# A change to a kernel

A Trainium2 kernel in raw Bass. Each change is traced through the code before it is run; then its result is given, and at the end why.

## The inputs

From the reference program:

~~~python
kernel_name = 'mk_gnn_resnorm_d4_gnn_r8_d2a9d0'
~~~

The reference program's inputs, by name, type and shape:

~~~text
x: float32 [512, 512]
src: int32 [16384]
dst: int32 [16384]
edge_weight: float32 [16384]
L0_gnn_Wqkv: float32 [1536, 512]
L0_gnn_bqkv: float32 [1536]
L0_gnn_Wo: float32 [512, 512]
L0_gnn_bo: float32 [512]
L0_gnn_W1: float32 [512, 512]
L0_gnn_b1: float32 [512]
L0_gnn_g1: float32 [512]
L0_gnn_beta1: float32 [512]
L0_gnn_g2: float32 [512]
L0_gnn_beta2: float32 [512]
L1_gnn_wc: float32 [512, 512]
L1_gnn_wn: float32 [512, 512]
L1_gnn_bias: float32 [512]
L2_gnn_Wq: float32 [512, 512]
L2_gnn_bq: float32 [512]
L2_gnn_Wk: float32 [512, 512]
L2_gnn_bk: float32 [512]
L2_gnn_Wv: float32 [512, 512]
L2_gnn_bv: float32 [512]
L2_gnn_Wo: float32 [512, 512]
L2_gnn_bo: float32 [512]
L2_gnn_W1: float32 [512, 1024]
L2_gnn_b1: float32 [1024]
L2_gnn_W2: float32 [1024, 512]
L2_gnn_b2: float32 [512]
L2_gnn_g1: float32 [512]
L2_gnn_be1: float32 [512]
L2_gnn_g2: float32 [512]
L2_gnn_be2: float32 [512]
L3_gnn_W: float32 [512, 1024]
L3_gnn_b: float32 [512]
~~~

## The kernel

This version passes the check below. Parts that the changes do not touch are left out, as marked.

~~~python
import concourse.bass as bass
from concourse import mybir
from contextlib import ExitStack
FP32 = mybir.dt.float32
BF16 = mybir.dt.bfloat16
FP16 = mybir.dt.float16
I32 = mybir.dt.int32
ALU = mybir.AluOpType
ACT = mybir.ActivationFunctionType
AX = mybir.AxisListType
P = 128
N = 512
D = 512
NB = N // P
H = 8
HD = D // H
# ... lines 17 to 19 left out
WIN = 32
NWIN = N // WIN
GI = 4
# ... lines 23 to 26 left out
BIT = 16.0
# ... lines 28 to 32 left out
SCALE = HD ** -0.5
R = 4
NU = 2 * NB
# ... lines 36 to 41 stand in the diff
    order = []
    def add(stage, index, engine):
        order.append(((stage,) + tuple(index), engine))
    for b in range(NB):
        add("QT", (b,), "A")
    for b in range(NB):
        add("KT", (b,), "A")
    for c, names in enumerate(beside_scatter()):
        for name in names:
            add(name[0], name[1:], "A")
        for b in range(NB):
            if c == min(b * NB + NB - 1 + AHEAD, NI - 1):
# ... lines 54 to 66 stand in the diff
        if b < NB:
            add("HT", (b,), "A")
        if b:
            add("W1", (b - 1,), "D")
    for b in range(NB + 1):
        if b:
# ... lines 73 to 78 stand in the diff
        add("SUM", (b,), "D")
    for b in range(NB + 1):
        if b < NB:
            add("X2T", (b,), "A")
        if b:
            add("V2", (b - 1,), "D")
    for b in range(NB):
        add("KT2", (b,), "A")
# ... lines 87 to 110 left out
POS = {name: k for k, (name, _) in enumerate(ORDER)}
# ... lines 112 to 119 left out
    bank_at, before, last_in, turn, held = {}, {}, {}, 0, None
# ... lines 121 to 127 left out
        before[name] = last_in.get(turn % R)
# ... lines 129 to 134 left out
def gnn_program(nc, a, out):
    ctx = ExitStack()
    with ctx:
        def sb(name, shape, dt=FP32):
            return ctx.enter_context(nc.sbuf_tensor(name, shape, dt))
        def sem(name):
            return ctx.enter_context(nc.semaphore(name))
        X = sb("X", [P, NB, D])
        HH = sb("HH", [P, NB, D])
        RB = sb("RB", [P, NB, D])
        QB = sb("QB", [P, NB, N])
        KB = sb("KB", [P, NB, N])
        VB = sb("VB", [P, NB, D])
        WA = sb("WA", [P, 4, NB, D])
        XT = WA[:, 3, :, :]
        WB = sb("WB", [P, NB, D])
        WC = sb("WC", [P, NB, D])
        A_SD = sb("A_SD", [P, NB, N])
        W_SD = sb("W_SD", [P, NB, N])
        G = sb("G", [P, E_])
        probs = G[:, :].rearrange("p (k n) -> p k n", n=N)
# ... lines 156 to 159 left out
        sT = G[:, 0:8192].rearrange("p (s h n) -> p s h n", s=4, h=H)
        top = G[:, 8192:8448]
        sum_tree = G[:, 9216:11264].rearrange("p (s h n) -> p s h n", s=2, h=4)
        share = G[:, 11264:11520]
        NADJ = HH
        FT = WA[:, 1:3, :, :].rearrange("p w f n -> p (w f) n")
# ... lines 166 to 172 stand in the diff
        ident = sb("ident", [P, P])
        ones_row = sb("ones_row", [1, P])
        eps = sb("eps", [P, 1])
        st = sb("st", [P, STAT_SLOTS, 8])
        mv = sb("mv", [P, STAT_SLOTS, 2])
        sd = sb("sd", [P, STAT_SLOTS, 1])
        rstd = sb("rstd", [P, STAT_SLOTS, 1])
# ... lines 180 to 185 stand in the diff
        base_row = sb("base_row", [1, NG + 8])
        base_i = sb("base_i", [1, NG], I32)
        packed_i = sb("packed_i", [1, NI], I32)
        window_i = sb("window_i", [1, NWIN], I32)
        wide_i = sb("wide_i", [1, 1], I32)
        row = sb("row", [1, 4 * P])
        hf = HH[:, :, :].rearrange("p b n -> p (b n)")
# ... lines 193 to 201 left out
        lo_key = hf[:, 1408:1472].bitcast(BF16)
        column_key = hf[:, 1472:1536].bitcast(BF16)
        last_weight = hf[:, 1536:1664]
        mm = hf[:, 1664:1666]
        base_bc = hf[:, 1666:1666 + NG]
        lo_i = hf[:, 1730:1858].bitcast(I32)
# ... lines 208 to 213 stand in the diff
        code_l = G[:, 4096:6144].bitcast(BF16).rearrange("p (t k) -> p t k", k=32)
        code_r = G[:, 6144:8192].bitcast(BF16).rearrange("p (t k) -> p t k", k=32)
# ... lines 216 to 229 left out
        bank_all = ctx.enter_context(nc.psum_tensor("banks", [P, 4, 512], FP32))
        bank = [bank_all[:, i, :] for i in range(4)]
# ... lines 232 to 239 left out
        ring_full = sem("ring_full")
        act_emptied = sem("act_emptied")
        dve_emptied = sem("dve_emptied")
# ... lines 243 to 276 left out
        count_built = sem("count_built")
        dve_step = sem("dve_step")
        act_step = sem("act_step")
        pool_step = sem("pool_step")
# ... lines 281 to 286 stand in the diff
        std_ready = sem("std_ready")
        h_ready = sem("h_ready")
# ... lines 289 to 291 left out
        degree_ready = sem("degree_ready")
# ... lines 293 to 305 left out
        def wait_emptied(eng, name):
            engine, count = EMPTIED[name]
            eng.wait_ge(act_emptied if engine == "A" else dve_emptied, count)
        def wait_full(eng, name):
            eng.wait_ge(ring_full, POS[name] + 1)
        def bank_of(name):
# ... lines 312 to 317 stand in the diff
                     "col", "wqk2", "wv2", "wo2", "w12a", "w12b", "w22", "w3a", "w3b"] + VECTORS_0 + VECTORS_2
        all_loads += [f"{name}_{k}" for name in ("xT", "wq0") for k in range(NB)]
# ... lines 320 to 324 left out
        def _(sp):
            def load(name, dst, src):
                sp.dma_start(dst, src).then_inc(loads[name], 16)
# ... lines 328 to 341 left out
            sp.wait_ge(bias_built, 1)
            load("x", X[:, :, :], blocks(a["x"]))
            load("wo0", WB[:, :, :], blocks(a["wo0"]))
# ... lines 345 to 351 stand in the diff
            sp.dma_start(wk2, blocks(a["wk2"])).then_inc(loads["wqk2"], 16)
            wait_full(sp, ("WO", NB - 1))
            load("wo2", WB[:, :, :], blocks(a["wo2"]))
            load("w22", w22, a["w22"].rearrange("(k p) n -> p k n", p=P))
            wait_full(sp, ("W1", NB - 1))
            load("wv2", WC[:, :, :], blocks(a["wv2"]))
            sp.wait_ge(x_ready, NB)
            for v in VECTORS_2:
# ... lines 360 to 366 stand in the diff
                sp.wait_ge(h_ready, 2 * NB + b + 1)
                sp.dma_start(out[b * P:(b + 1) * P, :], HH[:, b, :]).then_inc(out_stored, 16)
            sp.wait_ge(out_stored, 16 * NB)
        @block.gpsimd
        def _(pool):
            steps = [0]
            def link(ins):
                steps[0] += 1
                ins.then_inc(pool_step, 1)
                pool.wait_ge(pool_step, steps[0])
            link(pool.memset(ident[:, :], 0.0))
            pool.affine_select(out=ident[:, :], in_=ident[:, :], compare_op=ALU.not_equal, fill=1.0, base=0,
                               pattern=[[-1, P]], channel_multiplier=1).then_inc(consts, 1)
# ... lines 380 to 388 left out
            pool.iota(column(code_r, CODE), pattern=[[0, NT // 8], [P, 2], [0, 4]], base=0, channel_multiplier=1,
                      allow_small_or_imprecise_dtypes=True).then_inc(code_column, 1)
            pool.iota(iota_2[:, :, :], pattern=[[1, P], [0, 2]], base=0, channel_multiplier=0,
                      allow_small_or_imprecise_dtypes=True).then_inc(consts, 1)
            pool.wait_ge(consts, 1)
# ... lines 394 to 399 stand in the diff
                win = A_SD[:, :, bass.ds(base, WIN)]
                pool.tensor_tensor(win, win, cnt_g[:, q, :, :], ALU.add).then_inc(group_added, 1)
# ... lines 402 to 407 left out
            pool.memset(A_SD[:, :, :], 0.0).then_inc(zeroed, 1)
            link(pool.memset(W_SD[:, :, :], NEG))
            for b in range(NB):
                pool.affine_select(out=W_SD[:, b, :], in_=W_SD[:, b, :], compare_op=ALU.not_equal, fill=0.0,
                                   base=b * P, pattern=[[-1, N]], channel_multiplier=1).then_inc(diag_set, 1)
            pool.iota(window_i[:, :], pattern=[[WIN, NWIN]], base=0, channel_multiplier=0).then_inc(zeroed, 1)
# ... lines 414 to 416 left out
            wide = pool.value_load(wide_i[0:1, 0:1], min_val=0, max_val=1)
            with pool.If(wide < 1):
                with pool.Fori(0, NI) as i:
                    for q in range(GI):
                        base = pool.value_load(base_i[0:1, bass.ds(i * GI + q, 1)], min_val=0, max_val=N - WIN)
                        add_counts(i * GI + q, q, base)
            with pool.Else():
                with pool.Fori(0, NWIN) as w:
                    with pool.Fori(0, NI) as i:
                        for q in range(GI):
                            base = pool.value_load(window_i[0:1, bass.ds(w, 1)], min_val=0, max_val=N - WIN)
                            add_counts(w * NG + i * GI + q, q, base)
            pool.engine_nop().then_inc(count_built, 1)
            pool.wait_ge(loads["bv0"], 16)
            for b in range(NB):
                wait_emptied(pool, ("V", b))
                pool.tensor_tensor(VB[:, b, :], VB[:, b, :], vec[:, slot["bv0"], :], ALU.add).then_inc(values_ready, 1)
# ... lines 434 to 439 left out
            pool.wait_ge(row_max, H * NB)
# ... lines 441 to 456 left out
            for b in range(NB):
                pool.tensor_scalar(NADJ[:, b, :], A_DS[:, b, :], 0.0, 1.0 / H, ALU.is_equal,
                                   ALU.mult).then_inc(notadj_ready, 1)
            for u in range(NU - 1):
# ... lines 461 to 463 left out
                e, t = sT[:, u % 4, :, :], sum_tree[:, u % 2, :, :]
                link(pool.tensor_tensor(t, e[:, 0:4, :], e[:, 4:8, :], ALU.add))
# ... lines 466 to 472 stand in the diff
            for b in range(NB):
                pool.wait_ge(h_ready, NB + b + 1)
                resid(RB[:, b, :], HH[:, b, :], "b22")
# ... lines 476 to 479 left out
        def _(act):
            act.wait_ge(consts, 1)
            act.wait_ge(pads_cleared, 2)
            for code, k, value in ((code_l, CODE, 1.0), (code_l, CODE + 2, 1.0), (code_r, CODE + 1, 1.0),
                                   (code_r, CODE + 2, -CODE * BIT * BIT)):
                act.activation(code[:, :, k], ident[:, :], ACT.Copy, bias=value, scale=0.0).then_inc(code_column, 1)
            act.wait_ge(bits_ready, 1)
            act.activation(code_r[:, :, 0:CODE], bits_i[:, :, 0:CODE], ACT.Copy, bias=-BIT,
                           scale=2.0 * BIT).then_inc(code_ready, 1)
            act.wait_ge(loads["col"], 16)
            act.activation(q0s[:, 0, :], col[:, 0, :], ACT.Copy, scale=SCALE).then_inc(act_step, 1)
            act.activation(q0s[:, 1, :], col[:, 2, :], ACT.Copy, scale=SCALE).then_inc(act_step, 1)
            act.wait_ge(act_step, 2)
            def evac(name, dst, bias=None, scale=1.0, func=ACT.Identity, src=None):
                wait_full(act, name)
                src = bank_of(name)[:, :] if src is None else src(bank_of(name))
                if bias is None:
                    ins = act.activation(dst, src, ACT.Copy, scale=scale)
                else:
                    ins = act.activation(dst, src, func, bias=bias, scale=scale)
                ins.then_inc(act_emptied, 1)
            def turned(name, dst, b):
                evac(name, dst[:, :, b * P:(b + 1) * P], src=lambda t: t[:, :].rearrange("p (k n) -> p k n", k=NB))
            n_std = [0]
            def std():
                act.wait_ge(stats_ready, n_std[0] + 1)
                k = n_std[0] % STAT_SLOTS
                act.activation(sd[:, k, :], mv[:, k, 1:2], ACT.Sqrt, bias=eps[:, :]).then_inc(std_ready, 1)
                n_std[0] += 1
# ... lines 509 to 511 left out
            for r in range(4):
                act.wait_ge(codes_turned, 2 * r + 2)
                act.activation(rows_r[:, r * 1024:(r + 1) * 1024], turned_codes[1], ACT.Copy).then_inc(rows_r_ready, 1)
            for b in range(NB):
                evac(("QT", b), QB[:, b, :], bias=q0s[:, 0, b:b + 1], scale=SCALE)
            def early_hots(c):
# ... lines 518 to 520 left out
                act.activation(src_hot_of(c), src_hot_of(c), ACT.Relu, bias=1.0, scale=-1.0).then_inc(early_ready, 1)
# ... lines 522 to 526 left out
            def widen(slot_, hot_, ready, lap):
# ... lines 528 to 530 left out
                act.activation(src_wide[:, slot_, :, :, :], hot_,
                               ACT.Copy).then_inc(src_wide_ready, 1)
# ... lines 533 to 539 left out
            def take_counts(g, q):
                act.wait_ge(group_full, g + 1)
                act.wait_ge(group_added, g + 1)
                act.activation(cnt_g[:, q, :, :], group_bank[q][:, 0, :, :], ACT.Copy).then_inc(count_ready, 1)
            act.wait_ge(base_ready, 1)
            wide = act.value_load(wide_i[0:1, 0:1], min_val=0, max_val=1)
# ... lines 546 to 558 left out
            with act.Else():
# ... lines 560 to 563 left out
                with act.Fori(0, NWIN) as w:
                    with act.Fori(0, NI) as i:
                        widen(0, src_hot[:, 0, :, :, :], (src_hot_ready, w * NI + (i + 1)), None)
                        for q in range(GI):
# ... lines 568 to 590 stand in the diff
                turned(("HT", b), XT, b)
                norms_ahead(b + 1, 1)
            for _ in range(2 * NB - 3):
                std()
            for b in range(NB + 1):
                if b:
# ... lines 597 to 604 stand in the diff
                turned(("X2T", b), XT, b)
                if b == 0:
                    std()
            for b in range(NB):
                evac(("KT2", b), KB[:, b, :], bias=col[:, 3, b:b + 1])
            for b in range(NB):
                evac(("QT2", b), QB[:, b, 0:UN], bias=q0s[:, 1, b:b + 1], scale=SCALE, src=lambda t: t[:, 0:UN])
            def exp2(u):
                wait_emptied(act, ("ST", u, H // 2 - 1))
                act.activation(sT[:, u % 4, :, :], sT[:, u % 4, :, :], ACT.Exp).then_inc(soft_exp, 1)
            act.preload_act_table_set("natural_log_exp_and_others")
            def invert(u):
                act.wait_ge(soft_sum, u + 1)
                act.activation(sum_tree[:, u % 2, 3, :], sum_tree[:, u % 2, 0, :], ACT.Ln).then_inc(log_ready, 1)
                act.wait_ge(log_ready, u + 1)
                act.activation(sum_tree[:, u % 2, 3, :], sum_tree[:, u % 2, 3, :], ACT.Exp,
                               scale=-1.0).then_inc(inverse_ready, 1)
# ... lines 622 to 628 stand in the diff
                act.activation(FT[:, f, half * UN:(half + 1) * UN], src, ACT.Relu,
                               bias=col[:, 4 + f // NB, f % NB:f % NB + 1]).then_inc(
                                   act_emptied if half else side_evacuated, 1)
            for u in range(NU):
                if u == NU - 1:
                    take_out(0)
                exp2(u)
                if u < NB:
                    act.wait_ge(query_full, u + 1)
                    act.activation(QB[:, u, UN:N], bank[2 + u % 2][:, 0:UN], ACT.Identity, bias=q0s[:, 1, u:u + 1],
                                   scale=SCALE).then_inc(query_taken, 1)
# ... lines 640 to 645 left out
            for b in range(NB // 2):
                act.wait_ge(side_full, 2 + b + 1)
                act.activation(XT[:, :, b * P:(b + 1) * P], bank[b].rearrange("p (k n) -> p k n", k=NB),
                               ACT.Copy).then_inc(side_evacuated, 1)
# ... lines 650 to 669 left out
        def _(dve):
            steps = [0]
            def link(ins):
                steps[0] += 1
                ins.then_inc(dve_step, 1)
                dve.wait_ge(dve_step, steps[0])
# ... lines 676 to 798 left out
            with dve.If(wide < 1):
# ... lines 800 to 803 left out
                for c in range(NI):
                    g, more = c * GI, c + 2 < NI
                    for q in range(GI):
# ... lines 807 to 809 left out
                        if q < GI - 1 or c + 1 < NI:
                            base = window_start(word, (q + 1) % GI)
# ... lines 812 to 818 left out
            with dve.Else():
                dve.tensor_copy(dst_rel, dstT).then_inc(rebuild_step, 1)
                with dve.Fori(0, NWIN) as w:
# ... lines 822 to 824 left out
                    dve.scalar_tensor_tensor(out=in_window, in0=dst_rel, scalar=float(WIN), in1=in_window,
                                             op0=ALU.is_lt, op1=ALU.mult).then_inc(rebuild_step, 1)
# ... lines 827 to 829 left out
                    dve.tensor_tensor(window_key, window_key, in_window, ALU.mult).then_inc(rebuild_step, 1)
                    dve.wait_ge(rebuild_step, w * 6 + 5)
                    dve.tensor_scalar(column_key, window_key, 1.0, None, ALU.subtract).then_inc(rebuild_step, 1)
                    with dve.Fori(0, NI) as i:
# ... lines 834 to 839 left out
                        for q in range(GI):
                            g = w * NG + i * GI + q
# ... lines 842 to 891 stand in the diff
                ins.then_inc(dve_step, 1)
                return steps[0]
# ... lines 894 to 917 left out
            def take(name, dst, resid):
                wait_full(dve, name)
                dve.tensor_tensor(dst, bank_of(name)[:, :], resid, ALU.add).then_inc(dve_emptied, 1)
            def take_scaled(name, dst, scale, resid):
                wait_full(dve, name)
                dve.scalar_tensor_tensor(out=dst, in0=bank_of(name)[:, :], scalar=scale, in1=resid, op0=ALU.mult,
                                         op1=ALU.add).then_inc(dve_emptied, 1)
            def take_side(b):
                dve.wait_ge(side_full, b + 1)
                dve.tensor_tensor(HH[:, b, :], bank[b], RB[:, b, :], ALU.add).then_inc(side_taken, 1)
            def affine_norms(name, resids, gain, shift, first=0, end=NB, side=False):
                taken = [None] * NB
                for b in range(first, end + 1):
# ... lines 931 to 948 left out
                    if b > first:
                        scaled(HH[:, b - 1, :], HH[:, b - 1, :], shift, r, c).then_inc(h_ready, 1)
            def double_norms(name, resids, gain, shift_of):
                inner, outer = [None] * NB, [None] * NB
                for b in range(NB + 2):
# ... lines 954 to 960 left out
                    if b >= 2:
                        normed(X[:, b - 2, :], X[:, b - 2, :], q).then_inc(x_ready, 1)
# ... lines 963 to 974 left out
            def plain_norms(name, scales, dst, done):
                taken = [None] * NB
                for b in range(NB + 1):
# ... lines 978 to 984 left out
                    if b:
                        normed(dst[:, b - 1, :], HH[:, b - 1, :], r).then_inc(done, 1)
# ... lines 987 to 990 left out
            affine_norms("WO", 0, "g10", vec[:, slot["be10"], :])
            double_norms("W1", 2 * NB, "g20", lambda b: QB[:, b, :])
            for b in range(NB):
# ... lines 994 to 1005 stand in the diff
                wait_full(dve, ("ST", u, H // 2 - 1))
# ... lines 1007 to 1015 stand in the diff
                wait_emptied(dve, ("ST", u, H // 2 - 1))
            def weigh(u):
# ... lines 1018 to 1021 left out
                dve.tensor_tensor(e, e, share.rearrange("p (h n) -> p h n", h=1).broadcast_to([P, H, UN]),
                                  ALU.mult).then_inc(soft_ready, 1)
# ... lines 1024 to 1028 left out
            dve.wait_ge(soft_exp, NU)
# ... lines 1030 to 1032 left out
            dve.wait_ge(soft_sum, NU - 1)
# ... lines 1034 to 1047 left out
        def _(pe):
            def claim(name):
                if RING_BEFORE[name]:
                    wait_emptied(pe, RING_BEFORE[name])
                return bank_of(name)
            def product(name, lhs, rhs_, n_k=NB):
                t = claim(name)
                for k in range(n_k):
                    last = nc.tensor.matmul(t[:, :], lhs(k), rhs_(k), start=(k == 0), stop=(k == n_k - 1))
                last.then_inc(ring_full, 1)
            def turn(name, block_of):
                t = claim(name)
                for k in range(NB):
                    last = nc.tensor.transpose(t[:, k * P:(k + 1) * P], block_of(k), ident[:, :])
                last.then_inc(ring_full, 1)
            def cols(t, k, b):
                return t[:, k, b * P:(b + 1) * P]
# ... lines 1065 to 1151 left out
            def group(g, q, slot_, hot_):
# ... lines 1153 to 1157 left out
                for j in range(2):
                    last = nc.tensor.matmul(weights, src_wide[:, slot_, q, :, j], weight_hot[:, slot_, q, :, j],
                                            start=False, stop=(j == 1), skip_group_check=True)
                last.then_inc(group_full, 1)
            def value_pass(c):
                b, k = c // NB, c % NB
                t = claim(("V", b)) if k == 0 else bank_of(("V", b))
                last = nc.tensor.matmul(t[:, :], cols(XT, k, b), WA[:, 2, k, :], start=(k == 0), stop=(k == NB - 1))
                if k == NB - 1:
                    last.then_inc(ring_full, 1)
            for c in range(AHEAD):
                beside(c)
            wide = pe.value_load(wide_i[0:1, 0:1], min_val=0, max_val=1)
# ... lines 1171 to 1190 left out
                        hots(w * NI + (i + 1), w * NI * GI + (i + 3) * GI)
                        for q in range(GI):
                            group(w * NG + i * GI + q, q, 0, src_hot[:, 0, :, :, :])
# ... lines 1194 to 1230 stand in the diff
                    pe.wait_ge(h_ready, b + 1)
                    turn(("HT", b), lambda k: cols(HH, b, k))
                if b:
                    wait_emptied(pe, ("HT", b - 1))
                    product(("W1", b - 1), lambda k: cols(XT, k, b - 1), lambda k: WC[:, k, :])
            pe.wait_ge(loads["wcn"], 32)
            for b in range(NB + 1):
                if b:
                    wait_emptied(pe, ("X1T", b - 1))
                    product(("BETA", b - 1), lambda k: cols(XT, k, b - 1), lambda k: wcn[:, 1, k, :])
# ... lines 1241 to 1249 stand in the diff
            pe.wait_ge(loads["wv2"], 16)
            for b in range(NB + 1):
                if b < NB:
                    pe.wait_ge(x_ready, NB + b + 1)
                    turn(("X2T", b), lambda k: cols(X, b, k))
# ... lines 1255 to 1259 left out
            for b in range(NB):
                t = claim(("QT2", b))
                for k in range(NB):
                    last = nc.tensor.matmul(t[:, 0:UN], cols(wq2, k, b), XT[:, k, 0:UN], start=(k == 0),
                                            stop=(k == NB - 1))
                last.then_inc(ring_full, 1)
            def later_queries(b):
                if b >= 2:
                    pe.wait_ge(query_taken, b - 1)
                for k in range(NB):
                    last = nc.tensor.matmul(bank[2 + b % 2][:, 0:UN], cols(wq2, k, b), XT[:, k, UN:N], start=(k == 0),
                                            stop=(k == NB - 1))
                last.then_inc(query_full, 1)
            def out_of(j, half):
                return bank[2 * half + j // 2][:, j % 2 * UN:(j % 2 + 1) * UN]
            def others_out(u):
                m, half = u % NB, u // NB
# ... lines 1277 to 1281 left out
            def heads_out(u):
                m, half = u % NB, u // NB
                pe.wait_ge(soft_ready, u + 1)
                for h in range(H):
                    last = nc.tensor.matmul(out_of(h // 2, half)[h % 2 * HD:(h % 2 + 1) * HD, :],
                                            VB[:, m, h * HD:(h + 1) * HD], sT[:, u % 4, UNIT_HEADS.index(h), :],
                                            start=False, stop=(m == NB - 1), skip_group_check=True)
                    if m == NB - 1 and h % 4 == 3:
                        last.then_inc(out_full, 1)
                if m < NB - 1:
                    last.then_inc(head_done, 1)
            def scores(u):
                m, n = u % NB, slice(u // NB * UN, (u // NB + 1) * UN)
                for p in range(0, H // 2, 2):
                    pair = [claim(("ST", u, p)), claim(("ST", u, p + 1))]
                    for i in range(2):
                        for j, t in enumerate(pair):
                            h = UNIT_HEADS[2 * (p + j) + i]
                            r = slice((h % 2) * HD, (h % 2 + 1) * HD)
                            last = nc.tensor.matmul(t[:, i * UN:(i + 1) * UN], KB[r, h // 2, m * P:(m + 1) * P],
                                                    QB[r, h // 2, n], start=True, stop=True)
                            if i == 1:
# ... lines 1304 to 1310 stand in the diff
            def hidden(f, half, t):
                w1 = WC if f < NB else W_SD
                for k in range(NB):
                    last = nc.tensor.matmul(t, cols(w1, k, f % NB), XT[:, k, half * UN:(half + 1) * UN], start=(k == 0),
                                            stop=(k == NB - 1))
                last.then_inc(ring_full if half else side_full, 1)
# ... lines 1317 to 1330 left out
            side_product(1)
            for u in range(NU - 3, NU):
# ... lines 1333 to 1339 stand in the diff
                pe.wait_ge(h_ready, NB + b + 1)
                for k in range(NB):
                    last = nc.tensor.transpose(bank[b][:, k * P:(k + 1) * P], cols(HH, b, k), ident[:, :])
                last.then_inc(side_full, 1)
# ... lines 1344 to 1381 left out
    def turned(w):
        return np.ascontiguousarray(np.asarray(w).T)
# ... lines 1384 to 1404 left out
~~~

## The check

Each version is built for the chip and then run in the instruction-level simulator with its race detector on. The run must end, and the outputs must be finite and agree with the reference within bounds. A version can fail by a data race, a semaphore race, a deadlock, NaN or inf, wrong values, a read of memory that it has not written, or a refusal by the build. The simulator fills memory that was never written with NaN and refuses most reads of bytes that still belong to an earlier tile. The race detector takes semaphore waits and drains, with what follows from them, as order. Queue order serves between TensorE's matmuls and transposes, except in the row-tile case below; on another engine it does not order a compute instruction's write after an earlier compute instruction's read, whatever the distance. It also counts as data races, when nothing orders them, two engines on one PSUM bank and 32-partition quadrant, reads included; two matmuls from different row tiles of one tiling mode into one bank and quadrant; and two Pool instructions in which different Q7 cores both read or both write the same 16 partitions, the cores being counted from each operand's start partition. A wait on an engine's compute instruction covers its earlier compute instructions. Most reads of SBUF or PSUM bytes last written under another tensor's name are refused, padding included.

## Change 1, to the kernel above

~~~diff
--- before.py
+++ after.py
@@ -36,6 +36,9 @@
 UN = N // 2
 STAT_SLOTS = 4
 UNIT_HEADS = [0, 2, 1, 3, 4, 6, 5, 7]
+TURNED_BY = ["DADA", "DDAD"]
+def rows_of(u):
+    return [(u // 2 * 2 + j % 2, u % 2 * 2 + j // 2) for j in range(NB)]
 def beside_scatter():
     return [[("S", 2 * (c // NB), c % NB), ("S", 2 * (c // NB) + 1, c % NB)] for c in range(NI)]
 def ring_order():
@@ -54,13 +57,11 @@
                 add("V", (b,), "A")
     for b in range(NB):
         add("BD", (b,), "AD"[b % 2])
-    for h in range(H):
-        for b in range(NB):
-            add("PT", (h, b), "AD"[b % 2])
-        if 2 <= h < 2 + NB:
-            add("AD", (h - 2,), "D")
-    for b in range(NB):
-        add("OT", (b,), "A")
+    for u in range(NU + 1):
+        for j in range(NB if u < NU else 0):
+            add("PT", (u, j), TURNED_BY[u % 2][j])
+        if u:
+            add("IB", (u - 1,), "A")
     for b in range(NB):
         add("WO", (b,), "D")
     for b in range(NB + 1):
@@ -73,6 +74,8 @@
             add("BETA", (b - 1,), "A")
         if b < NB:
             add("X1T", (b,), "A")
+        for k in range(0 if b else NB):
+            add("AD", (k,), "A")
         if b:
             add("ALPHA", (b - 1,), "D")
     for b in range(NB):
@@ -166,7 +169,9 @@
         w3 = G[:, 0:4096].rearrange("p (w k n) -> p w k n", w=2, k=NB)
         A_DS = WA[:, 0, :, :]
         B_DS = WA[:, 1, :, :]
-        probsT = [XT, WA[:, 2, :, :]]
+        probsT = [w.rearrange("p k n -> p (k n)").rearrange("p (i k n) -> p i k n", i=2, n=UN)
+                  for w in (XT, WA[:, 2, :, :])]
+        attended = KB
         vec = sb("vec", [P, 9, D])
         col = sb("col", [P, 6, NB])
         q0s = sb("q0s", [P, 2, NB])
@@ -180,6 +185,7 @@
         nmax = sb("nmax", [P, H * NB])
         row_sums = sb("row_sums", [P, H * NB])
         inverse_sums = sb("inverse_sums", [P, H * NB])
+        pick = sb("pick", [NB, 2, P])
         cnt_s = sb("cnt_s", [P, NB])
         cnt_d = sb("cnt_d", [P, NB])
         rc = sb("rc", [P, 2, NB])
@@ -208,6 +214,8 @@
         hi_i = hf[:, 1858:1986].bitcast(I32)
         in_window = hf[:, 1730:1858]
         window_key = hf[:, 1858:1986]
+        inverse_rows = hf[0:NB, 1536:1536 + 2 * P].rearrange("p (s n) -> p s n", s=2)
+        inverse_wide = hf[:, 1024:1024 + 2 * UN].rearrange("p (s n) -> p s n", s=2)
         ident_16 = sb("ident_16", [P, P], BF16)
         iota_2 = sb("iota_2", [P, P, 2], BF16)
         bits_i = G[:, 0:4096].bitcast(I32).rearrange("p (t k) -> p t k", k=32)
@@ -281,6 +289,12 @@
         row_max = sem("row_max")
         exp_done = sem("exp_done")
         out_full = sem("out_full")
+        pair_out = sem("pair_out")
+        inverse_done = sem("inverse_done")
+        inverse_turned = sem("inverse_turned")
+        inverse_taken = sem("inverse_taken")
+        attended_ready = sem("attended_ready")
+        pick_ready = sem("pick_ready")
         head_done = sem("head_done")
         out_taken = sem("out_taken")
         stats_ready = sem("stats_ready")
@@ -312,6 +326,8 @@
             return ring[RING_BANK[name]]
         def src_hot_at(c):
             return (early_ready, c + 1) if c < EARLY else (src_hot_ready, c + 1 - EARLY)
+        def outputs_of(u):
+            return bank[u % NB][:, u // NB * UN:(u // NB + 1) * UN]
         def blocks(w):
             return w.rearrange("(k p) n -> p k n", p=P)
         all_loads = ["src", "dst", "ew", "wk0", "wv0", "x", "wo0", "w10", "wcn", "bias1", "b3",
@@ -345,7 +361,7 @@
             load("w10", WC[:, :, :], blocks(a["w10"]))
             wait_full(sp, ("BD", NB - 1))
             load("w12b", W_SD[:, :, :], blocks(a["w12"][:, D:2 * D]))
-            wait_full(sp, ("PT", H - 1, NB - 1))
+            wait_full(sp, ("PT", NU - 1, NB - 1))
             sp.dma_start(wcn[:, 1, :, :], blocks(a["wn"])).then_inc(loads["wcn"], 16)
             sp.dma_start(wcn[:, 0, :, :], blocks(a["wc"])).then_inc(loads["wcn"], 16)
             sp.dma_start(wq2, blocks(a["wq2"])).then_inc(loads["wqk2"], 16)
@@ -360,7 +376,7 @@
                 load_vector(v)
             wait_full(sp, ("V2", NB - 1))
             load("w12a", WC[:, :, :], blocks(a["w12"][:, 0:D]))
-            sp.wait_ge(out_full, 2 * NB)
+            sp.wait_ge(out_full, NB)
             load("w3a", w3[:, 0, :, :], blocks(a["w3"][0:D, :]))
             load("w3b", w3[:, 1, :, :], blocks(a["w3"][D:2 * D, :]))
             for b in range(NB):
@@ -394,6 +410,9 @@
             pool.tensor_copy(ident_16[:, :], ident[:, :]).then_inc(consts, 1)
             pool.memset(ones_row[:, :], 1.0).then_inc(consts, 1)
             pool.memset(eps[:, :], EPS).then_inc(consts, 1)
+            link(pool.memset(pick[:, :, :], 0.0))
+            pool.affine_select(out=pick[:, :, :], in_=pick[:, :, :], compare_op=ALU.not_equal, fill=1.0, base=0,
+                               pattern=[[-2, 2], [-1, 2], [0, HD]], channel_multiplier=1).then_inc(pick_ready, 1)
             def add_counts(g, q, base):
                 pool.wait_ge(count_ready, g + 1)
                 pool.wait_ge(group_added, g + GI)
@@ -466,7 +485,7 @@
                 link(pool.tensor_tensor(t[:, 0:2, :], t[:, 0:2, :], t[:, 2:4, :], ALU.add))
                 pool.tensor_tensor(t[:, 0, :], t[:, 0, :], t[:, 1, :], ALU.add).then_inc(soft_sum, 1)
             pool.wait_ge(loads["be22"], 16)
-            pool.wait_ge(out_full, 2 * NB)
+            pool.wait_ge(out_full, NB)
             for b in range(NB):
                 resid(VB[:, b, :], X[:, b, :], "be22")
             pool.wait_ge(loads["b22"], 16)
@@ -568,23 +587,40 @@
                             take_counts(w * NG + i * GI + q, q)
             for b in range(0, NB, 2):
                 evac(("BD", b), B_DS[:, b, :])
-            def exp0(h, b):
-                k = h * NB + b
-                act.wait_ge(row_max, k + 1)
-                act.activation(probs[:, k, :], probs[:, k, :], ACT.Exp, bias=nmax[:, k:k + 1], scale=-1.0,
-                               accum_out=row_sums[:, k:k + 1]).then_inc(exp_done, 1)
-            for b in range(NB):
-                exp0(0, b)
-            for h in range(H):
-                for b in range(NB):
-                    if h + 1 < H:
-                        exp0(h + 1, b)
-                    if b % 2 == 0:
-                        if b == 0 and h >= 2:
-                            act.wait_ge(head_done, h - 1)
-                        turned(("PT", h, b), probsT[h % 2], b)
-            for b in range(NB):
-                turned(("OT", b), XT, b)
+            def exp0(u, j):
+                h, b = rows_of(u)[j]
+                k, row_ = h * NB + b, u * NB + j
+                act.wait_ge(row_max, row_ + 1)
+                act.activation(probs[:, k, :], probs[:, k, :], ACT.Exp, bias=nmax[:, row_:row_ + 1], scale=-1.0,
+                               accum_out=row_sums[:, row_:row_ + 1]).then_inc(exp_done, 1)
+            def take_turned(u, j):
+                if u >= 2:
+                    act.wait_ge(pair_out, u - 1)
+                evac(("PT", u, j), probsT[u % 2][:, j % 2, :, j // 2 * P:(j // 2 + 1) * P],
+                     src=lambda t: t[:, :].rearrange("p (k n) -> p k n", k=NB))
+            def take_inverse(u):
+                act.wait_ge(inverse_turned, u + 1)
+                act.activation(inverse_rows[:, u % 2, :], bank_of(("IB", u))[0:NB, UN:UN + P],
+                               ACT.Copy).then_inc(inverse_taken, 1)
+            def widen_inverse(u):
+                if u >= 2:
+                    act.wait_ge(attended_ready, u - 1)
+                evac(("IB", u), inverse_wide[:, u % 2, :], src=lambda t: t[:, 0:UN])
+            for j in range(NB):
+                exp0(0, j)
+            for u in range(NU):
+                for j in range(NB):
+                    if u + 1 < NU:
+                        exp0(u + 1, j)
+                    if j == 0 and u >= 2:
+                        widen_inverse(u - 2)
+                    if TURNED_BY[u % 2][j] == "A":
+                        take_turned(u, j)
+                if u:
+                    take_inverse(u - 1)
+            widen_inverse(NU - 2)
+            take_inverse(NU - 1)
+            widen_inverse(NU - 1)
             std()
             std()
             for b in range(NB):
@@ -597,8 +633,10 @@
                     evac(("BETA", b - 1), KB[:, b - 1, :])
                 if b < NB:
                     turned(("X1T", b), XT, b)
-                    if b < NB - 1:
-                        std()
+                for k in range(0 if b else NB):
+                    evac(("AD", k), A_DS[:, k, :])
+                if b < NB - 1:
+                    std()
             for _ in range(NB - 1):
                 std()
             for b in range(NB):
@@ -622,7 +660,7 @@
             def take_out(half):
                 n = slice(half * UN, (half + 1) * UN)
                 for i in range(2):
-                    act.wait_ge(out_full, NB + 2 * half + i + 1)
+                    act.wait_ge(out_full, 2 * half + i + 1)
                     act.activation(XT[:, 2 * i:2 * i + 2, n], bank[2 * half + i].rearrange("p (j n) -> p j n", n=UN),
                                    ACT.Copy).then_inc(out_taken, 1)
             def rectified(f, half, src):
@@ -842,50 +880,53 @@
                             fold(g, q, clear(g, q, w * WIN))
                     dve.tensor_scalar(dst_rel, dst_rel, float(WIN), None, ALU.subtract).then_inc(rebuild_step, 1)
             dve.engine_nop().then_inc(bias_built, 1)
-            def row_least(h, b):
-                k = h * NB + b
+            def row_least(u, j):
+                h, b = rows_of(u)[j]
+                k, row_ = h * NB + b, u * NB + j
                 dve.tensor_tensor_reduce(out=probs[:, k, :], in0=probs[:, k, :], in1=B_DS[:, b, :],
                                          scale=-1.0, scalar=3.0e38, op0=ALU.add, op1=ALU.min,
-                                         accum_out=nmax[:, k:k + 1]).then_inc(row_max, 1)
+                                         accum_out=nmax[:, row_:row_ + 1]).then_inc(row_max, 1)
+            def take_bias(b):
+                wait_full(dve, ("BD", b))
+                dve.tensor_copy(B_DS[:, b, :], bank_of(("BD", b))[:, :]).then_inc(dve_emptied, 1)
+            def take_turned(u, j):
+                if u >= 2:
+                    dve.wait_ge(pair_out, u - 1)
+                wait_full(dve, ("PT", u, j))
+                dve.tensor_copy(probsT[u % 2][:, j % 2, :, j // 2 * P:(j // 2 + 1) * P],
+                                bank_of(("PT", u, j))[:, :].rearrange("p (k n) -> p k n", k=NB)).then_inc(dve_emptied, 1)
+            def invert_sums(u):
+                own = slice(u * NB, (u + 1) * NB)
+                dve.wait_ge(exp_done, (u + 1) * NB)
+                dve.reciprocal(inverse_sums[:, own], row_sums[:, own]).then_inc(inverse_done, 1)
+            def take_attended(u):
+                n = slice(u % 2 * UN, (u % 2 + 1) * UN)
+                dve.wait_ge(pair_out, u + 1)
+                wait_emptied(dve, ("IB", u))
+                dve.tensor_tensor(attended[:, u // 2, n], outputs_of(u), inverse_wide[:, u % 2, :],
+                                  ALU.mult).then_inc(attended_ready, 1)
             wait_emptied(dve, ("S", H - 1, NB - 1))
-            for b in range(NB):
-                if b % 2:
-                    wait_full(dve, ("BD", b))
-                    dve.tensor_copy(B_DS[:, b, :], bank_of(("BD", b))[:, :]).then_inc(dve_emptied, 1)
-                wait_emptied(dve, ("BD", b))
-                row_least(0, b)
-            for h in range(H):
-                for b in range(NB):
-                    if h + 1 < H:
-                        row_least(h + 1, b)
-                    if b % 2:
-                        if b == 1 and h >= 2:
-                            dve.wait_ge(head_done, h - 1)
-                        wait_full(dve, ("PT", h, b))
-                        dve.tensor_copy(probsT[h % 2][:, :, b * P:(b + 1) * P],
-                                        bank_of(("PT", h, b))[:, :].rearrange("p (k n) -> p k n", k=NB)
-                                        ).then_inc(dve_emptied, 1)
-                if 2 <= h < 2 + NB:
-                    wait_full(dve, ("AD", h - 2))
-                    dve.tensor_copy(A_DS[:, h - 2, :], bank_of(("AD", h - 2))[:, :]).then_inc(dve_emptied, 1)
-                if h == H - 2:
-                    dve.wait_ge(count_built, 1)
-                    dve.tensor_reduce(cnt_s[:, :], A_SD[:, :, :], AX.X, ALU.add).then_inc(degree_ready, 1)
-                    wait_emptied(dve, ("AD", NB - 1))
-                    dve.tensor_reduce(cnt_d[:, :], A_DS[:, :, :], AX.X, ALU.add).then_inc(degree_ready, 1)
-            dve.wait_ge(degree_ready, 2)
-            link(dve.reciprocal(rc[:, 0, :], cnt_s[:, :]))
-            link(dve.tensor_scalar(cnt_d[:, :], cnt_d[:, :], 1.0, None, ALU.max))
-            link(dve.reciprocal(rc[:, 1, :], cnt_d[:, :]))
-            dve.wait_ge(exp_done, H * NB)
-            link(dve.reciprocal(inverse_sums[:, :], row_sums[:, :]))
-            by_row = inverse_sums[:, :].rearrange("p (h b) -> p b h", b=NB)
-            for b in range(NB):
-                dve.wait_ge(out_full, b + 1)
-                dve.tensor_tensor(HH[:, b, :].rearrange("p (h d) -> p h d", h=H),
-                                  bank[b][:, :].rearrange("p (h d) -> p h d", h=H),
-                                  by_row[:, b, :].rearrange("p (h d) -> p h d", d=1).broadcast_to([P, H, HD]),
-                                  ALU.mult).then_inc(out_taken, 1)
+            wait_emptied(dve, ("BD", 0))
+            for j in range(2):
+                row_least(0, j)
+            take_bias(1)
+            wait_emptied(dve, ("BD", 1))
+            for j in range(2, NB):
+                row_least(0, j)
+            take_bias(3)
+            wait_emptied(dve, ("BD", 2))
+            wait_emptied(dve, ("BD", 3))
+            for u in range(NU):
+                for j in range(NB):
+                    if u + 1 < NU:
+                        row_least(u + 1, j)
+                    if j == 1 and u >= 2:
+                        take_attended(u - 2)
+                    if TURNED_BY[u % 2][j] == "D":
+                        take_turned(u, j)
+                invert_sums(u)
+            for u in range(NU - 2, NU):
+                take_attended(u)
             n_stats = [0]
             def step(ins):
                 steps[0] += 1
@@ -994,12 +1035,19 @@
                 dve.wait_ge(resid_ready, 3 * NB + b + 1)
                 take(("ALPHA", b), RB[:, b, :], RB[:, b, :])
             wait_emptied(dve, ("ALPHA", NB - 1))
+            dve.wait_ge(count_built, 1)
+            link(dve.tensor_reduce(cnt_s[:, :], A_SD[:, :, :], AX.X, ALU.add))
+            link(dve.reciprocal(rc[:, 0, :], cnt_s[:, :]))
             plain_norms("SUM", rc[:, 0, :], X, x_ready)
             dve.wait_ge(loads["bv2"], 16)
             for b in range(NB):
                 wait_full(dve, ("V2", b))
                 dve.tensor_tensor(VB[:, b, :], bank_of(("V2", b))[:, :], vec[:, slot["bv2"], :],
                                   ALU.add).then_inc(dve_emptied, 1)
+            wait_emptied(dve, ("AD", NB - 1))
+            link(dve.tensor_reduce(cnt_d[:, :], A_DS[:, :, :], AX.X, ALU.add))
+            link(dve.tensor_scalar(cnt_d[:, :], cnt_d[:, :], 1.0, None, ALU.max))
+            link(dve.reciprocal(rc[:, 1, :], cnt_d[:, :]))
             def edges_of(u):
                 return A_DS[:, u % NB, u // NB * UN:(u // NB + 1) * UN]
             def center(u):
@@ -1007,9 +1055,9 @@
                 link(dve.tensor_reduce(top, ring_all[:, :, :].rearrange("p r (i n) -> p n (r i)", n=UN), AX.X,
                                        ALU.max))
                 if 4 <= u < NU - 1:
-                    dve.wait_ge(head_done, H - 1 + u - 3)
+                    dve.wait_ge(head_done, u - 3)
                 if u == NU - 1:
-                    dve.wait_ge(out_full, NB + 2)
+                    dve.wait_ge(out_full, 2)
                 dve.tensor_tensor(sT[:, u % 4, :, :], ring_all[:, :, :].rearrange("p r (i n) -> p (r i) n", n=UN),
                                   top.rearrange("p (h n) -> p h n", h=1).broadcast_to([P, H, UN]),
                                   ALU.subtract).then_inc(dve_emptied, H // 2)
@@ -1194,37 +1242,41 @@
             pe.wait_ge(bias_built, 1)
             for b in range(NB):
                 turn(("BD", b), lambda k: cols(W_SD, k, b))
-            for h in range(H + 1):
-                if h < H:
-                    for b in range(NB):
-                        pe.wait_ge(exp_done, h * NB + b + 1)
-                        turn(("PT", h, b), lambda k: cols(probs, h * NB + b, k))
-                if h == 0:
+            for u in range(NU + 1):
+                for j in range(NB if u < NU else 0):
+                    h, b = rows_of(u)[j]
+                    pe.wait_ge(exp_done, u * NB + j + 1)
+                    turn(("PT", u, j), lambda k: cols(probs, h * NB + b, k))
+                if u == 0:
                     continue
-                if 2 <= h < 2 + NB:
-                    pe.wait_ge(count_built, 1)
-                    turn(("AD", h - 2), lambda k: cols(A_SD, k, h - 2))
-                g = h - 1
-                if g == 0:
+                v = u - 1
+                pe.wait_ge(inverse_done, v + 1)
+                wide = claim(("IB", v))
+                nc.tensor.transpose(wide[0:NB, UN:UN + P], inverse_sums[:, v * NB:(v + 1) * NB],
+                                    ident[:, :]).then_inc(inverse_turned, 1)
+                if v == 0:
                     pe.wait_ge(values_ready, NB)
-                wait_emptied(pe, ("PT", g, NB - 2))
-                wait_emptied(pe, ("PT", g, NB - 1))
-                for b in range(NB):
-                    for m in range(NB):
-                        last = nc.tensor.matmul(bank[b][:, g * HD:(g + 1) * HD],
-                                                probsT[g % 2][:, m, b * P:(b + 1) * P],
-                                                VB[:, m, g * HD:(g + 1) * HD], start=(m == 0), stop=(m == NB - 1))
-                    if g == H - 1:
-                        last.then_inc(out_full, 1)
-                if g < H - 1:
-                    last.then_inc(head_done, 1)
-            for b in range(NB):
-                pe.wait_ge(out_taken, b + 1)
-                turn(("OT", b), lambda k: cols(HH, b, k))
+                    pe.wait_ge(pick_ready, 1)
+                for j in range(NB):
+                    wait_emptied(pe, ("PT", v, j))
+                if v >= NB:
+                    pe.wait_ge(attended_ready, v - NB + 1)
+                for m in range(NB):
+                    for i in range(2):
+                        h = v // 2 * 2 + i
+                        last = nc.tensor.matmul(outputs_of(v)[i * HD:(i + 1) * HD, :], VB[:, m, h * HD:(h + 1) * HD],
+                                                probsT[v % 2][:, i, m, :], start=(m == 0), stop=(m == NB - 1),
+                                                skip_group_check=True)
+                last.then_inc(pair_out, 1)
+                pe.wait_ge(inverse_taken, v + 1)
+                for b in range(2):
+                    last = nc.tensor.matmul(wide[:, b * P:(b + 1) * P], pick[:, b, :], inverse_rows[:, v % 2, :],
+                                            start=True, stop=True)
+                last.then_inc(ring_full, 1)
             pe.wait_ge(loads["wo0"], 16)
             for b in range(NB):
-                wait_emptied(pe, ("OT", b))
-                product(("WO", b), lambda k: cols(XT, k, b), lambda k: WB[:, k, :])
+                pe.wait_ge(attended_ready, NU - 1 + b // 2)
+                product(("WO", b), lambda k: cols(attended, k, b), lambda k: WB[:, k, :])
             pe.wait_ge(loads["w10"], 16)
             for b in range(NB + 1):
                 if b < NB:
@@ -1241,9 +1293,14 @@
                 if b < NB:
                     pe.wait_ge(x_ready, b + 1)
                     turn(("X1T", b), lambda k: cols(X, b, k))
+                if b == 0:
+                    pe.wait_ge(count_built, 1)
+                    for m in range(NB):
+                        turn(("AD", m), lambda k: cols(A_SD, k, m))
                 if b:
                     product(("ALPHA", b - 1), lambda k: cols(XT, k, b - 1), lambda k: wcn[:, 0, k, :])
             wait_emptied(pe, ("BETA", NB - 1))
+            wait_emptied(pe, ("AD", NB - 1))
             for b in range(NB):
                 product(("SUM", b), lambda k: cols(A_DS, k, b), lambda k: KB[:, k, :])
             pe.wait_ge(loads["wqk2"], 32)
@@ -1304,7 +1361,7 @@
                                 last.then_inc(ring_full, 1)
             def side_product(b):
                 if b == 0:
-                    pe.wait_ge(out_taken, NB + 2)
+                    pe.wait_ge(out_taken, 2)
                 for k in range(NB):
                     last = nc.tensor.matmul(bank[b], cols(XT, k, b), WB[:, k, :], start=(k == 0), stop=(k == NB - 1))
                 last.then_inc(side_full, 1)
@@ -1333,7 +1390,7 @@
                 heads_out(u)
             for b in range(NB // 2, NB):
                 if b == NB // 2:
-                    pe.wait_ge(out_taken, 2 * NB)
+                    pe.wait_ge(out_taken, NB)
                 product(("WO2", b), lambda k: cols(XT, k, b), lambda k: WB[:, k, :])
             for b in range(NB // 2):
                 pe.wait_ge(side_taken, b + 1)
~~~

### Trace

1. The hunks, in order.
- Names: `TURNED_BY` and `rows_of` are new. Ring order becomes PT(u,0..3) then IB(u-1), with OT dropped. AD becomes an "A" tile after X1T(0).
- Buffers: `probsT` is re-viewed as [P,2,4,256]. `attended = KB`. `pick` [4,2,128] is new. `inverse_rows` is HH floats 1536:1792 on partitions 0-3, and `inverse_wide` is HH floats 1024:1536.
- Six semaphores are added, and `outputs_of(u)` is half of `bank[u % 4]`.
- SP: PT wait renamed, `out_full` 8 to 4. Pool: builds `pick`, and waits `out_full` 4.
- ACT: unit loop, AD evacuation, `take_out` count.
- DVE: unit loop, degree reductions moved, `center` counts.
- PE: unit loop, WO from `attended`, AD moved, `out_taken` counts.

2. Mapping. `rows_of(0)` = (0,0),(1,0),(0,1),(1,1); `rows_of(1)` = (0,2),(1,2),(0,3),(1,3); `rows_of(7)` = (6,2),(7,2),(6,3),(7,3). All 32 rows appear once. Row (h,b) is turned into `probsT[u % 2][:, j % 2, :, j // 2 * P...]`: head i=j%2, key block k, query columns. The matmul with `VB[:, m, h * HD...]` gives features i*64.. on partitions and 256 queries on columns. `attended[:, u // 2, n]` is therefore the transposed attention output that WO needs.

3. Is the normaliser row-correct? `pick` gets 1 where j-2b-i = 0, with i repeated over 64 columns. Output b, feature f selects row j=2b+f//64, exactly `rows_of`'s j. The pattern counts 2·2·64=256 match the 256 free elements. The memset is ordered by `link`, and PE waits `pick_ready`. The IB matmuls have K=4, both operands at partition 0, output 128×128. Their second `start=True` clears bits but not data, as the Trainium skill's PSUM page states. Values are right.

4. Evacuation order against ORDER. ACT: BD0, BD2, PT(0,1), PT(0,3), PT(1,2), IB0, PT(2,1), PT(2,3), PT(3,2)? ORDER has IB1 between PT(2,·) and PT(3,·). In the u=3 trip `widen_inverse(1)` runs at j=0, before PT(3,2), so it agrees. At the end PT(7,2), IB6, IB7 agree. DVE: BD1, BD3, PT(0,0), PT(0,2), PT(1,0), PT(1,1), PT(1,3), also in order. PE issues PT(u,·) then IB(u-1), each with one `ring_full`.

5. Can the unit loops deadlock? PE trip 1 needs `inverse_done` 1 (DVE end of trip 0), then `inverse_taken` 1 (ACT end of trip 1). ACT trip 1 needs `row_max` up to 12, which DVE gives in trip 1 before anything of unit 2. With PT(0,0) in slot 0, IB0 has slot 0 and PT(2,3) reuses it. ACT empties IB0 after exp0(3,0), which needs only DVE's first row_least of trip 2. DVE's `take_attended(0)` comes after that row_least. Middle, v=4: PE in trip 5 waits `attended_ready` 1, given in DVE trip 2. Last, v=7: it waits 4, given in DVE trip 5. No cycle.

6. Bias reads. Units 0 j=0,1 need block 0: `wait_emptied(dve, ("BD", 0))`. j=2,3 need block 1, taken then waited. Unit 1 needs blocks 2,3, both waited before the loop. Closed.

7. Buffer reuse. `probsT[u % 2]` is rewritten after `pair_out` u-1, which means unit u-2 is done. `inverse_rows` slot u%2: take_inverse(2) comes after widen_inverse(0), whose `ring_full` wait covers PE's read. `inverse_wide`: `attended_ready` u-1 means take_attended(u-2) completed. `outputs_of(4)` shares bank 0 with unit 0; `attended_ready` 1 keeps DVE's read off PE's write. Units i=0 and i=1 occupy different quadrants, so `start=True` of one leaves the other's bits alone. For v≥4 the clear touches only finished sums.

8. The IB bank: does ACT's read meet a PE write? After the transpose into columns 256:384, PE writes only `outputs_of(v)` until `pe.wait_ge(inverse_taken, v + 1)`. No collision.

9. HH aliases. `inverse_rows` covers `last_weight`, `mm`, `base_bc` and part of `lo_i`. ACT writes it after `inverse_turned`, behind DVE's `inverse_done`, so DVE's and PE's earlier uses are covered; ACT's own are covered through `exp_done`. `inverse_wide` is first written after IB0 is full, and that follows `values_ready`, so Pool's counting is also finished. Some hf views are in left-out lines; this chain covers DVE, PE and Pool uses of that range.

10. Does WO's write into HH race? DVE reads `inverse_wide` (HH block 2) in take_attended(7), then writes HH block 2 from WO(2). Same-engine order is not enough. WO(2) waits `attended_ready` NU-1+1=8 on PE before its `ring_full`, so the read completed. WO(0) and WO(1) wait 7, which covers units 0,2,4,6 for queries 0..255, and write HH blocks 0 and 1 only. Block 3 holds `inverse_rows`, read by PE earlier in its queue.

11. `attended` in KB: old key readers are on PE before `pair_out`, which DVE waits. BETA overwrites KB after PE's WO products. XT is free of WO now; HT follows unit 6's reads.

12. AD moved. If W1(3) is at p, then X1T0 is p+1 and AD0..AD3 p+2..p+5, with predecessors HT3, W1(2), W1(3), X1T0. AD2 needs DVE to take W1(3). ACT has issued 5 of `double_norms`' stds before its loop. By the statistics order i0; i1,o0; i2,o1 the first five precede i3, which itself needs W1(3); so DVE reaches that take without a sixth std. The lines inside `double_norms` are partly left out, but the two-stage dependence supports this. The std count stays 3, under `if b < NB - 1`.

13. Degrees. cnt_s now follows `count_built`, reciprocal linked, before SUM's norms. SUM waits `wait_emptied(pe, ("AD", NB - 1))`. cnt_d follows the same AD wait, each in-place op linked. No printed line overwrites A_SD, and the 4096-float w22 cannot fit its 2048 floats. `degree_ready` has no remaining printed wait. Uses of `rc[:, 1]` are left out.

14. Counts. `out_full` now totals 2+2=4, and take_out waits 1,2,3,4. `head_done` for u=4,5,6 waits 1,2,3, matching heads_out 0,1,2; u=7 waits `out_full` 2 for unit 3. `out_taken` 2 and 4 come from ACT alone. SP and Pool wait 4. These close.

15. Operands. take_attended has one PSUM input and one SBUF input. The transposing matmul has input [128,4] and fp32 output [4,128]. `pick` adds 1 KiB per partition. The full space total cannot be formed because allocations are left out.

16. Weighing. No fault emerges. The riskiest new access is DVE's overwrite of HH block 2 after `inverse_wide`, closed by `pe.wait_ge(attended_ready, NU - 1 + b // 2)`. Residual risk sits in left-out users of `rc[:, 1]`, of HH and of space. The forecast is that the version runs and agrees.

Verdict before the run: it passes the check (chance of passing: 82 in 100).

### Result

The version passed the check. It also gave the right result on a Trainium2 chip.

## Why change 1 passed

A near version failed with a data race:

~~~text
PsumBankConflict: PSUM bank conflict (core 0): PE WRITE(banks) and the earlier DVE READ(banks) both use PSUM bank 0, partitions 0-31, and nothing orders them: the earlier instruction is DVE instruction #384 and engine PE is only synchronized with DVE instructions through #381.
Prior Instruction I-3063 : DVE TensorTensor wait:S[act_emptied]>=50 out=[dt.float32@KB_set:[[2048, 128], [1, 256]]] in=[dt.float32@banks_set:[[2048, 128], [1, 256]], dt.float32@HH_set+1024:[[2048, 128], [1, 256]]] op=AluOpType.mult  update:S[attended_ready]++1
[cut]
~~~

From that version to this one (the hunks that bear on the fault; 3 others are left out):

~~~diff
--- before.py
+++ after.py
@@ -326,4 +327,6 @@
         def src_hot_at(c):
             return (early_ready, c + 1) if c < EARLY else (src_hot_ready, c + 1 - EARLY)
+        def outputs_of(u):
+            return bank[u % NB][:, u // NB * UN:(u // NB + 1) * UN]
         def blocks(w):
             return w.rearrange("(k p) n -> p k n", p=P)
@@ -901,5 +904,5 @@
                 dve.wait_ge(pair_out, u + 1)
                 wait_emptied(dve, ("IB", u))
-                dve.tensor_tensor(attended[:, u // 2, n], bank[u // 2][:, n], inverse_wide[:, u % 2, :],
+                dve.tensor_tensor(attended[:, u // 2, n], outputs_of(u), inverse_wide[:, u % 2, :],
                                   ALU.mult).then_inc(attended_ready, 1)
             wait_emptied(dve, ("S", H - 1, NB - 1))
@@ -1248,5 +1251,4 @@
                     continue
                 v = u - 1
-                g, n = v // 2, slice(v % 2 * UN, (v % 2 + 1) * UN)
                 pe.wait_ge(inverse_done, v + 1)
                 wide = claim(("IB", v))
@@ -1258,8 +1260,10 @@
                 for j in range(NB):
                     wait_emptied(pe, ("PT", v, j))
+                if v >= NB:
+                    pe.wait_ge(attended_ready, v - NB + 1)
                 for m in range(NB):
                     for i in range(2):
-                        h = 2 * g + i
-                        last = nc.tensor.matmul(bank[g][i * HD:(i + 1) * HD, n], VB[:, m, h * HD:(h + 1) * HD],
+                        h = v // 2 * 2 + i
+                        last = nc.tensor.matmul(outputs_of(v)[i * HD:(i + 1) * HD, :], VB[:, m, h * HD:(h + 1) * HD],
                                                 probsT[v % 2][:, i, m, :], start=(m == 0), stop=(m == NB - 1),
                                                 skip_group_check=True)
~~~

The easiest place to break was DVE's read of the attention sums in `take_attended`, with PE running ahead. Two engines on one PSUM bank and 32-partition quadrant must be ordered even when their columns differ. That rule is in the PSUM skill page, and the message enforces it.

The near version read `bank[u // 2][:, n]`, so units 0 and 1 shared bank 0. Its message names a DVE read of `banks_set`, 256 columns wide, multiplied by `HH_set+1024` into `KB_set` at offset 0. That is `take_attended(0)`. The PE write is most likely unit 1's matmul into the other half of bank 0. PE was synchronized with DVE only through #381, and the read is #384.

In this version `outputs_of(u)` uses `bank[u % NB]`, so units 0 to 3 have banks 0 to 3. Bank 0 returns only at v = 4, where `pe.wait_ge(attended_ready, v - NB + 1)` waits for 1, the increment of that very read. At v = 7 it waits for 4, given by `take_attended(3)` in DVE trip 5. DVE reaches each of these without needing the waiting PE write, so the order costs no cycle. A run on the chip also gave the right result.

The trace in hindsight. Step 7 decided it: bank 0 is shared by units 0 and 4, and `attended_ready` 1 orders them. The last step ranked the `inverse_wide` overwrite as riskiest, while the near version failed on the bank.

Step 5 is false where it says `row_max` 12 comes "before anything of unit 2". Counts 9 to 12 are unit 2's own rows, from `row_least(2, j)` in DVE trip 1. The absence of a cycle still stands.

Steps 9, 12 and 13 rested partly on left-out lines: HH views, the body of `double_norms`, and the place and size of `w22` and uses of `rc[:, 1]`. The pass settles the doubts about space for this version, and those about waits and values on the paths that this run took.

To carry over. When matmul outputs are packed as halves of a PSUM bank and another engine reads finished halves while TensorE continues, check order per bank and quadrant, and check that the first matmul returning to a bank waits for the read of its earlier half.
